# A change to a kernel

A Trainium2 kernel in raw Bass. Each change is traced through the code before it is run; then its result is given, and at the end why.

## The inputs

From the reference program:

~~~python
kernel_name = 'mk_recurrent_d2_jaxref_r8_3e0e69'
~~~

The reference program's inputs, by name, type and shape:

~~~text
L0_attn_x: float32 [8, 512, 128]
L0_attn_Wq: float32 [128, 128]
L0_attn_bq: float32 [128]
L0_attn_Wk: float32 [128, 128]
L0_attn_bk: float32 [128]
L0_attn_Wv: float32 [128, 128]
L0_attn_bv: float32 [128]
L0_attn_Wo: float32 [128, 128]
L0_attn_bo: float32 [128]
L0_ffn_ln_w: float32 [128]
L0_ffn_ln_b: float32 [128]
L0_ffn_router_w: float32 [128, 8]
L0_ffn_gate_w: float32 [8, 128, 256]
L0_ffn_up_w: float32 [8, 128, 256]
L0_ffn_down_w: float32 [8, 256, 128]
L0_ffn_sh_gate: float32 [128, 256]
L0_ffn_sh_up: float32 [128, 256]
L0_ffn_sh_down: float32 [256, 128]
L1_attn_W_in: float32 [128, 256]
L1_attn_conv_w: float32 [256, 1, 4]
L1_attn_conv_b: float32 [256]
L1_attn_W_x: float32 [256, 40]
L1_attn_W_dt: float32 [8, 256]
L1_attn_b_dt: float32 [256]
L1_attn_A_log: float32 [256, 16]
L1_attn_D: float32 [256]
L1_attn_W_out: float32 [256, 128]
L1_ffn_w_gate: int32 [384, 128]
L1_ffn_w_up: int32 [384, 128]
L1_ffn_w_down: int32 [128, 384]
~~~

## The kernel

This version passes the check below. Parts that the changes do not touch are left out, as marked.

~~~python
import concourse.bass as bass
from concourse import mybir
from contextlib import ExitStack
def attention_moe_mamba_ffn(nc, t, out):
    fp32 = mybir.dt.float32
    i32 = mybir.dt.int32
    u32 = mybir.dt.uint32
    ALU = mybir.AluOpType
    ACT = mybir.ActivationFunctionType
    X = mybir.AxisListType.X
    ds = bass.ds
    P = 128
    NB, L, D = t["x"].shape
    TPB = L // P
    NT = NB * TPB
    NE = t["router"].shape[1]
    I = t["gate"].shape[2]
# ... lines 18 to 21 left out
    KH = DI // P
# ... lines 23 to 31 left out
    with ctx:
        def sb(name, shape, dt=fp32):
            return ctx.enter_context(nc.sbuf_tensor(name, shape, dt))
        def sem(name):
            return ctx.enter_context(nc.semaphore(name))
# ... lines 37 to 41 left out
        x_all = sb("x_all", [P, NT, D])
# ... lines 43 to 50 left out
        psum = ctx.enter_context(nc.psum_tensor("psum", [P, 8, 512], fp32))
# ... lines 52 to 66 left out
        xn1T_all = vo_all[:, :, :].rearrange("p j d -> p (j d)")
# ... lines 68 to 83 left out
        ident = const[:, 0:P]
# ... lines 85 to 89 left out
        bank = [psum[:, i, :] for i in range(8)]
        s_passed = sem("waits_passed")
        def alone(eng):
            eng.sem_inc(s_passed, 1)
        s_w = sem("weights_loaded")
        s_we = sem("attention_and_expert_weights_loaded")
        s_lw = sem("layer1_weights_loaded")
        s_x = [sem(f"x_loaded_{i}") for i in range(NB)]
        s_amin = sem("p4_A_bounded")
        s_aexp = sem("p4_A_exp")
# ... lines 100 to 113 left out
        with ExitStack() as ph:
# ... lines 115 to 119 left out
            std = sb1("std", [P, 2, NT])
# ... lines 121 to 142 left out
            S = {n: sem("p1_" + n) for n in
                 ("xn", "z", "xT_ps", "zT_ps", "xnT", "nfT", "vo_ps", "vo", "logit_ps", "top", "half", "score",
                  "nf_ps", "xs")}
            s_dve = sem("p1_dve_step")
            s_var = sem("p1_variance_ready")
            s_std = sem("p1_std_ready")
            s_eps = sem("p1_eps_set")
            s_rs = sem("p1_rstd_ready")
            s_zero = sem("p1_zeros_ready")
            s_zd = sem("p1_slots_zeroed")
            s_ids = sem("p1_row_numbers_ready")
            s_ones = sem("p1_bv_ones")
            s_bvb = sem("p1_bv_broadcast")
            s_wvo = sem("p1_wvo_ps")
            s_wvo_sb = sem("p1_wvo_sb")
            s_vob = sem("p1_vo_bias_ready")
            s_oh = sem("p2_onehot_ready")
            s_cnt = sem("p2_counts_ps")
# ... lines 161 to 196 left out
            def _(pe):
                def turn_x(b):
                    pe.wait_ge(S["xn"], b + 1)
# ... lines 200 to 203 left out
                    ins.then_inc(S["xT_ps"], 1)
# ... lines 205 to 253 left out
            def _(act):
# ... lines 255 to 262 left out
                def turned_x(b):
                    act.wait_ge(S["xT_ps"], b + 1)
                    nc.scalar.activation(xnT_all[:, b * L:(b + 1) * L], bank[bX[b % 2]], ACT.Copy).then_inc(S["xnT"], 1)
                def turned_z(b):
                    act.wait_ge(S["zT_ps"], b + 1)
                    nc.scalar.activation(nfT_all[:, b * L:(b + 1) * L], bank[bZ[b % 2]], ACT.Identity,
                                         bias=cols[:, 3:4], scale=cols[:, 2:3]).then_inc(S["nfT"], 1)
# ... lines 270 to 300 left out
            def _(dve):
# ... lines 302 to 306 left out
                def norms(b):
                    dve.wait_ge(s_rs, 1)
                    for i in tiles(b):
                        ins = nc.vector.tensor_scalar(res_all[:, i, :], x_all[:, i, :], mean_r[:, i:i + 1],
                                                      rstd1[:, i:i + 1], ALU.subtract, ALU.mult)
                    ins.then_inc(S["xn"], 1)
# ... lines 313 to 320 left out
                def values(b):
                    dve.wait_ge(S["vo_ps"], b + 1)
                    nc.vector.tensor_tensor(vo_all[:, b * TPB:(b + 1) * TPB, :],
                                            bank[bV].rearrange("p (j d) -> p j d", d=D),
                                            vobias[:, None, :].to_broadcast([P, TPB, D]), ALU.add).then_inc(S["vo"], 1)
# ... lines 326 to 347 left out
                nc.vector.reciprocal(rstd1[:, :], std[:, 0, :]).then_inc(s_rs, 1)
# ... lines 349 to 387 left out
                dve.sem_inc(s_oh, 1)
# ... lines 389 to 416 left out
        with ExitStack() as ph:
# ... lines 418 to 437 left out
            S = {n: sem("p3_" + n) for n in names}
            s_sc = sem("p3_scattered")
            s_cr = sem("p3_credits_given")
            def at(b, n, c):
                return (b + 1) * names[n] + c
# ... lines 443 to 446 left out
            xT = over[:, 512:512 + 2 * P].rearrange("p (u s) -> p u s", s=P)
# ... lines 448 to 452 left out
            E = {n: sem("p4_" + n) for n in ("xT_ps", "xT", "gu_ps", "th", "ha", "hm", "hT_ps", "hT", "y_ps", "y")}
            s_in = [sem(f"p4_slots_loaded_{i}") for i in range(XN)]
            s_out = [sem(f"p4_rows_sent_{i}") for i in range(UN)]
# ... lines 456 to 461 left out
            def _(sp):
# ... lines 463 to 478 left out
                sp.dma_start(taps_b, t["conv_w"].rearrange("c k -> (c k)").rearrange("(a n) -> a n", a=1)
                             .to_broadcast([P, TAPS * DI])).then_inc(s_lw, 16)
# ... lines 481 to 484 left out
                for u in range(SLOT_TILES - XN):
                    sp.wait_ge(E["xT_ps"], u + 1)
# ... lines 487 to 489 left out
            def _(pool):
                for n, per in names.items():
                    pool.sem_inc(S[n], per)
# ... lines 493 to 505 left out
            def _(pe):
# ... lines 507 to 529 left out
                    def w(n, c):
                        pe.wait_ge(S[n], at(b, n, c))
# ... lines 532 to 583 left out
                def turn_x(u):
                    pe.wait_ge(s_in[u % XN], 16 * (u // XN + 1))
                    if u >= 2:
                        pe.wait_ge(E["xT"], u - 1)
                    else:
                        pe.wait_ge(S["u"], at(NB - 1, "u", TPB - 1 + u))
                    nc.tensor.transpose(bank[u % 2][:, 0:P], xs_t[:, u % XN, 0:D], ident).then_inc(E["xT_ps"], 1)
# ... lines 591 to 593 left out
                def up(u):
                    pe.wait_ge(E["xT"], u + 1)
# ... lines 596 to 602 left out
                def turn_h(u):
# ... lines 604 to 610 left out
                    for k in range(KI):
                        ins = nc.tensor.transpose(bank[4 + u % 2][:, k * P:(k + 1) * P],
                                                  hm[:, u % 2, k * P:(k + 1) * P], ident)
                    ins.then_inc(E["hT_ps"], 1)
                def dn(u):
# ... lines 616 to 618 left out
                    elif u == 1:
# ... lines 620 to 644 left out
            def _(act):
                def keys(b):
                    act.wait_ge(S["k_ps"], at(b, "k_ps", 1))
                    act.wait_ge(S["s_ps"], at(b, "s_ps", 0))
                    nc.scalar.activation(k_w[:, :], bank[6], ACT.Identity, bias=cols[:, 1:2]).then_inc(S["k_sb"], 1)
# ... lines 650 to 659 left out
                def round_(b, more):
                    def w(n, c):
                        act.wait_ge(S[n], at(b, n, c))
                    def probs(j):
# ... lines 664 to 667 left out
                        nc.scalar.activation(PR[:, j % 2, :], W[:, j % 2, :], ACT.Exp, bias=nbias[:, j:j + 1],
                                             scale=0.1, accum_out=rsum[:, j:j + 1]).then_inc(S["p"], 1)
                    def turned(j):
                        w("pT_ps", j + 1)
                        w("o_ps", j + 1 - 2)
                        nc.scalar.activation(PT[:, j % 2, :, :], bank[2 + j % 2].rearrange("p (c s) -> p c s", s=P),
                                             ACT.Copy).then_inc(S["pT_sb"], 1)
                    probs(0)
                    turned(0)
# ... lines 677 to 679 left out
                    turned(1)
# ... lines 681 to 684 left out
                    turned(2)
# ... lines 686 to 690 left out
                    turned(3)
# ... lines 692 to 700 left out
                def x_out(u):
                    act.wait_ge(E["xT_ps"], u + 1)
                    if u >= 2:
                        act.wait_ge(E["gu_ps"], u - 1)
                    nc.scalar.activation(xT[:, u % 2, :], bank[u % 2][:, 0:P], ACT.Copy).then_inc(E["xT"], 1)
# ... lines 706 to 729 left out
            def _(dve):
                def attended(b):
                    dve.wait_ge(S["rinv"], at(b, "rinv", 1))
                    dve.wait_ge(S["o_ps"], at(b, "o_ps", TPB))
                    nc.vector.tensor_tensor(attn_all[:, ds(b * TPB, TPB), :],
                                            bank[4].rearrange("p (j d) -> p j d", d=D),
                                            rinv[:, :, None].to_broadcast([P, TPB, D]), ALU.mult).then_inc(S["attn"], 1)
# ... lines 737 to 745 left out
                    def w(n, c):
                        dve.wait_ge(S[n], at(b, n, c))
# ... lines 748 to 816 left out
                def layer1_weights(k):
# ... lines 818 to 821 left out
                    elif k < 5:
# ... lines 823 to 826 left out
                    elif k < 7:
                        h = k - 5
                        nc.vector.tensor_scalar(W_outD[:, h, :], W_out[:, h, :], Dcol[:, h:h + 1], None, ALU.mult)
                    elif k < 10:
                        m = slice((k - 7) * 2 * P, (k - 6) * 2 * P)
                        nc.vector.tensor_scalar(wgu[:, m], wi[:, m], DEQUANT, None, ALU.mult)
                    elif k == 10:
                        nc.vector.tensor_scalar(wd[:, :, :].rearrange("p k d -> p (k d)"), wi[:, 2 * HID:3 * HID],
                                                0.5 * DEQUANT, None, ALU.mult)
                    elif k == 11:
# ... lines 837 to 842 left out
                        layer1_weights((u - 12) // 2)
        layer0.close()
        with ExitStack() as ph:
            def sb6(name, shape, dt=fp32):
                return ph.enter_context(nc.sbuf_tensor(name, shape, dt))
# ... lines 848 to 854 stand in the diff
            def B_pair(q):
                half = Bbc2 if q < NP // 2 else Bbc
                m = (2 * q) % (NS // 2)
                return half[:, m:m + 2, :]
            hring = xnT_all[:, :].rearrange("p (r n l) -> p r n l", n=2, l=L)
            dbx = nfT_all[:, :].rearrange("p (r n l) -> p r n l", n=2, l=L)
            dA = psum[:, 0:2 * RA, :].rearrange("p (r n) l -> p r n l", n=2)
# ... lines 862 to 868 stand in the diff
            tg = sb6("tg", [P, L])
            G1 = sb6("G1", [P, 2, L])
            ab = sb6("ab", [P, KH, L])
            rl = sb6("rl", [P, KH, L])
            lg = sb6("lg", [P, KH, L])
            e1 = sb6("e1", [P, KH, L])
            delta = sb6("delta", [P, 2, KH, L])
            du = sb6("du", [P, 2, KH, L])
            acc = sb6("acc", [P, 2, TPB, D])
            skip_sb = sb6("skip_sb", [P, 2, TPB, D])
            ts = sb6("ts", [P, len(ON_ACT), TPB, D])
            accP = sb6("accP", [P, TPB, D])
            ow = sb6("ow", [P, TPB, D])
            GROUPS = ((0,), (1, 2), (3, 4, 5, 6, 7))
            mean1 = sb6("mean1", [P, NT])
            var1 = sb6("var1", [P, NT])
            tmp1 = sb6("tmp1", [P, NT])
            std1 = sb6("std1", [P, NT])
            rs1 = sb6("rs1", [P, NT])
            eps1 = sb6("eps1", [P, 1])
            over = xnT_all[:, :]
            g_w = over[:, 4 * L:6 * L].rearrange("p (r l) -> p r l", l=L)
            sg = over[:, 6 * L:8 * L].rearrange("p (r l) -> p r l", l=L)
            xn1 = ts
            F = {n: sem("p5_" + n) for n in ("col", "si", "sg", "x1", "bn", "mv", "var", "std", "rs", "xn", "xT_ps", "xT")}
            s_moe = [sem(f"p5_gathered_{i}") for i in range(2)]
            s_set = sem("p6_zeros_set")
            s_bst = sem("p6_B_stored")
            s_bld = [sem(f"p6_B_loaded_{q}") for q in range(NP)]
            s_o = sem("p6_out_stored")
            names = {"xv_ps": KH, "yh": KH, "tc": KH, "xv": KH, "ff_ps": KF, "tf": KF, "fa": KF, "hf": KF,
                     "ssm_ps": 1, "ssm": 1, "C_ps": 1, "C": 1, "dn_ps": 1, "tg": 1, "G1": 1, "dt_ps": KH, "rl": KH,
                     "ey": 1, "lg": 1, "e1": 1, "corr": 1, "sp": 1, "delta": 1, "du": 1, "acc_ps": 1, "acc0": 1, "t": 1,
                     "ts": len(ON_ACT), "accP": len(ON_ACT),
                     "dA": 2 * NP, "dbx": 2 * NP, "scan": 2 * NP, "G": NS, "acc": len(ON_DVE) * TPB, "os": 1, "og": 1, "ow": 1}
            S = {n: sem("p6_" + n) for n in names}
            def at(b, n, c):
                return (b + 2) * names[n] + c
            bM, Gb = (4, 5), (6, 7)
            def drained(eng, b, n):
                if n < 0:
                    b, n = b - 1, n + NS
                if n in ON_ACT:
                    eng.wait_ge(S["ts"], at(b, "ts", ON_ACT.index(n) + 1))
                else:
                    eng.wait_ge(S["acc"], at(b, "acc", (ON_DVE.index(n) + 1) * TPB))
            def rounds(eng, round_):
                round_(-1, 1, scan=False, prep=True, ahead=True, end=False)
                round_(0, 0, scan=True, prep=True, ahead=True, end=False)
                with eng.Fori(0, (NB - 4) // 2) as r:
                    round_(r * 2 + 1, 1, scan=True, prep=True, ahead=True, end=True)
                    round_(r * 2 + 2, 0, scan=True, prep=True, ahead=True, end=True)
                round_(NB - 3, 1, scan=True, prep=True, ahead=True, end=True)
                round_(NB - 2, 0, scan=True, prep=True, ahead=False, end=True)
                round_(NB - 1, 1, scan=True, prep=False, ahead=False, end=True)
                round_(NB, 0, scan=False, prep=False, ahead=False, end=True)
            block = ph.enter_context(nc.Block())
            @block.sync
            def _(sp):
                def round_(b, p, scan, prep, ahead, end):
                    if prep:
# ... lines 930 to 933 left out
                    if end:
                        sp.wait_ge(S["ow"], at(b - 1, "ow", 1))
                        alone(sp)
                        sp.dma_start(out[ds(b - 1, 1)].rearrange("a (j p) d -> p (a j) d", p=P), ow[:, :, :])\
                            .then_inc(s_o, 16)
                    if prep:
                        sp.wait_ge(s_bst, (b + 3) * 16)
                        alone(sp)
                        for q in range(NP):
                            if not scan and q == NP // 2:
                                sp.wait_ge(F["sg"], NB)
                            sp.wait_ge(S["dbx"], at(b, "dbx", 2 * q + 2))
                            alone(sp)
                            sp.dma_start(B_pair(q), bt_dram[ds(b + 1, 1), 2 * q:2 * q + 2, :].to_broadcast([P, 2, L]))\
                                .then_inc(s_bld[q], 16)
                rounds(sp, round_)
                sp.wait_ge(s_o, 16 * (NB + 1))
            @block.gpsimd
            def _(pool):
                for n, per in names.items():
                    pool.sem_inc(S[n], 2 * per)
                pool.sem_inc(s_bst, 16)
                pool.sem_inc(s_o, 16)
                for b in range(NB):
                    if b >= 2:
                        pool.wait_ge(s_moe[b % 2], 16 * (b // 2))
                    pool.dma_start(res_all[:, b * TPB:(b + 1) * TPB, :],
                                   moe_dram[b * L:(b + 1) * L, :].rearrange("(j p) d -> p j d", p=P),
                                   accum_op=ALU.add).then_inc(s_moe[b % 2], 16)
                def round_(b, p, scan, prep, ahead, end):
                    def w(n, c):
                        pool.wait_ge(S[n], at(b + 1, n, c))
                    def sum_scaled(c, i):
                        pool.wait_ge(S["ts"], at(c, "ts", i + 1))
                        pool.wait_ge(S["accP"], at(c, "accP", i if i > 1 else 0))
                        if i == 1:
                            pool.wait_ge(S["og"], at(c - 1, "og", 1))
                        nc.gpsimd.tensor_tensor(accP[:, :, :], ts[:, 0, :, :] if i == 1 else accP[:, :, :],
                                                ts[:, i, :, :], ALU.add).then_inc(S["accP"], 2 if i == 1 else 1)
                    def output():
                        pool.wait_ge(S["acc"], at(b - 1, "acc", len(ON_DVE) * TPB))
                        pool.wait_ge(S["accP"], at(b - 1, "accP", len(ON_ACT)))
                        pool.wait_ge(s_o, b * 16)
                        nc.gpsimd.tensor_tensor(ow[:, :, :], acc[:, 1 - p, :, :], accP[:, :, :], ALU.add)\
# ... lines 978 to 980 left out
                        nc.gpsimd.tensor_tensor(ow[:, :, :], ow[:, :, :],
# ... lines 982 to 984 left out
                        nc.gpsimd.tensor_tensor(ow[:, :, :], ow[:, :, :], x_all[:, ds((b - 1) * TPB, TPB), :], ALU.add)\
                            .then_inc(S["ow"], 1)
                    def softplus_high():
                        w("lg", 1)
                        w("rl", KH)
                        w("delta", 0)
                        alone(pool)
                        nc.gpsimd.tensor_tensor(lg[:, :, :], lg[:, :, :], rl[:, :, :], ALU.add).then_inc(S["sp"], 1)
                    def softplus_low():
                        w("e1", 1)
                        nc.gpsimd.tensor_tensor(e1[:, :, :], ab[:, :, :], e1[:, :, :], ALU.add)\
                            .then_inc(S["corr"], 1)
                    def deltas():
                        w("sp", 1)
                        w("corr", 1)
                        pool.wait_ge(S["dA"], at(b, "dA", 0))
                        pool.wait_ge(S["du"], at(b, "du", 0))
                        nc.gpsimd.tensor_tensor(delta[:, 1 - p, :, :], e1[:, :, :], lg[:, :, :], ALU.add)\
                            .then_inc(S["delta"], 1)
                    def drives():
                        w("delta", 1)
                        w("xv", KH)
                        pool.wait_ge(S["dbx"], at(b, "dbx", 0))
                        nc.gpsimd.tensor_tensor(du[:, 1 - p, :, :], delta[:, 1 - p, :, :], xv[:, :, :], ALU.mult)\
                            .then_inc(S["du"], 1)
# ... lines 1010 to 1019 stand in the diff
                            if q == 6 and prep:
                                softplus_low()
                            if q == 7:
                                if prep:
                                    deltas()
                                sum_scaled(b, 1)
                            pool.wait_ge(s_bld[q], (b + 1) * 16)
                            for h in range(KH):
                                i = 2 * q + h
                                pool.wait_ge(S["scan"], at(b, "scan", i + 1 - R))
                                nc.gpsimd.tensor_tensor(dbx[:, i % R, :, :], B_pair(q),
                                                        du[:, p, h:h + 1, :].to_broadcast([P, 2, L]), ALU.mult)\
                                    .then_inc(S["dbx"], 1)
                        if prep:
                            drives()
# ... lines 1035 to 1040 stand in the diff
            def _(pe):
                def mm(o, l, r, start=True, stop=True):
                    return nc.tensor.matmul(o, l, r, start=start, stop=stop)
                def x_in(c, h):
                    if h == 0:
                        pe.wait_ge(S["hf"], at(c - 1, "hf", 0))
                    else:
                        pe.wait_ge(S["G1"], at(c - 1, "G1", 0))
                    for d in range(TAPS):
                        ins = mm(bank[bM[h]][:, d:L], W_taps[:, TAPS - 1 - d, h * P:(h + 1) * P],
                                 xn1T_all[:, ds(c * L, L - d)], d == 0, d == TAPS - 1)
                    ins.then_inc(S["xv_ps"], 1)
                def round_(b, p, scan, prep, ahead, end):
                    bS, bC, bD = (bM[1], bM[1], bM) if scan else (0, 1, (2, 3))
                    def w(n, c):
                        pe.wait_ge(S[n], at(b + 1, n, c))
                    def project(n):
                        if not scan:
                            return
                        q = n // 2
                        pe.wait_ge(S["scan"], at(b, "scan", 2 * q + 2))
                        drained(pe, b, n - 2)
                        for j in range(TPB):
                            for h in range(KH):
                                ins = mm(bank[Gb[n % 2]][:, j * P:(j + 1) * P],
# ... lines 1066 to 1068 left out
                    def ffn_up(k):
                        if prep:
# ... lines 1071 to 1074 left out
                        mm(bank[bM[0]], wgu[:, k * P:(k + 1) * P], xn1T_all[:, ds(b * L, L)])
                        mm(bank[bM[1]], wgu[:, HID + k * P:HID + (k + 1) * P], xn1T_all[:, ds(b * L, L)])\
                            .then_inc(S["ff_ps"], 1)
                    def ssm():
                        w("xv", KH)
                        for h in range(KH):
                            ins = mm(bank[bM[0]][0:RX, :], W_x[:, h, :], xv[:, h, :], h == 0, h == KH - 1)
                        ins.then_inc(S["ssm_ps"], 1)
                    def C_rows():
                        w("ssm", 1)
                        if scan:
                            w("acc0", 1)
                        for j in range(TPB):
                            ins = nc.tensor.transpose(bank[bC][:, j * P:(j + 1) * P],
                                                      ssmT[:, j * P:(j + 1) * P], ident)
                        ins.then_inc(S["C_ps"], 1)
                    def dt(h):
                        w("ssm", 1)
                        if h and scan:
# ... lines 1094 to 1101 left out
                    def ffn_down():
                        pe.wait_ge(S["hf"], at(b, "hf", KF))
                        for j in range(TPB):
                            for k in range(KF):
                                ins = mm(bank[bM[1]][:, j * P:(j + 1) * P], hff[:, k, j * P:(j + 1) * P], wd[:, k, :],
                                         k == 0, k == KF - 1)
                        ins.then_inc(S["dn_ps"], 1)
                    def first_preparation():
                        ssm()
                        dt(0)
                        dt(1)
                        turn(1)
                        turn(2)
                        skip()
# ... lines 1116 to 1124 stand in the diff
                    if scan and prep and not end:
                        pe.wait_ge(F["xT"], NB)
                    if prep and not scan:
                        first_preparation()
                        return
                    for q in range(NP):
                        if q:
                            project(2 * q - 2)
                            project(2 * q - 1)
                        if prep:
# ... lines 1135 to 1137 left out
                            elif q == 1:
# ... lines 1139 to 1141 left out
                        if scan:
                            if 2 <= q < 5:
                                ffn_up(q - 2)
                            elif q == 5:
                                ffn_down()
                        if q >= 6 and ahead:
                            x_in(b + 2, q - 6)
                    project(NS - 2)
                    project(NS - 1)
                def turn(i):
                    pe.wait_ge(F["xn"], i + 1)
                    if i >= 2:
                        pe.wait_ge(F["xT"], i - 1)
                    for j in range(TPB):
                        ins = nc.tensor.transpose(bank[Gb[i % 2]][:, j * P:(j + 1) * P], xn1[:, i % 4, j, :], ident)
                    ins.then_inc(F["xT_ps"], 1)
                pe.wait_ge(s_set, 1)
                turn(0)
                pe.wait_ge(F["xT"], 1)
                x_in(0, 0)
                x_in(0, 1)
                rounds(pe, round_)
            @block.scalar
            def _(act):
                nc.scalar.activation(std1[:, 0:1], b_dt[:, 0:1], ACT.Silu)
                def decays(b, p, q):
                    if q == 0:
                        act.wait_ge(S["delta"], at(b, "delta", 1))
                    for h in range(KH):
                        i = 2 * q + h
                        act.wait_ge(S["scan"], at(b, "scan", i + 1 - RA))
                        for k in range(2):
                            ins = nc.scalar.activation(dA[:, i % RA, k, 1:L], delta[:, p, h, 1:L], ACT.Exp,
                                                       scale=A[:, h, 2 * q + k:2 * q + k + 1])
                        ins.then_inc(S["dA"], 1)
                def gates(i):
                    act.wait_ge(s_moe[i % 2], 16 * (i // 2 + 1))
                    if i >= 2:
                        act.wait_ge(F["sg"], i - 1)
                    nc.scalar.activation(g_w[:, i % 2, :], res_all[:, i * TPB:(i + 1) * TPB, :]
                                         .rearrange("p j d -> p (j d)"), ACT.Silu).then_inc(F["si"], 1)
                def roots(g):
                    act.wait_ge(F["var"], g + 1)
                    c = slice(GROUPS[g][0] * TPB, (GROUPS[g][-1] + 1) * TPB)
                    nc.scalar.activation(std1[:, c], var1[:, c], ACT.Sqrt, bias=eps1[:, 0:1], scale=1.0 / D).then_inc(F["std"], 1)
                def turned(i):
                    act.wait_ge(F["xT_ps"], i + 1)
                    nc.scalar.activation(xn1T_all[:, i * L:(i + 1) * L], bank[Gb[i % 2]], ACT.Copy).then_inc(F["xT"], 1)
                def conv_silu(c, h):
                    act.wait_ge(S["xv_ps"], at(c, "xv_ps", h + 1))
                    act.wait_ge(S["xv"], at(c, "xv", h + 1 - KH))
                    nc.scalar.activation(tc_[:, h, :], bank[bM[h]], ACT.Tanh, bias=convb[:, h:h + 1])\
                        .then_inc(S["tc"], 1)
                    act.wait_ge(S["tc"], at(c, "tc", h + 1))
                    nc.scalar.activation(bank[bM[h]], bank[bM[h]], ACT.Identity, bias=convb[:, h:h + 1])\
                        .then_inc(S["yh"], 1)
                def scale_state(c, p, i):
                    n = ON_ACT[i]
                    act.wait_ge(S["G"], at(c, "G", n + 1))
                    act.wait_ge(S["C"], at(c, "C", 1))
                    act.wait_ge(S["accP"], at(c, "accP", max(i, 1) + 1 - len(ON_ACT)))
                    for j in range(TPB):
                        ins = nc.scalar.activation(ts[:, i, j, :], bank[Gb[n % 2]][:, j * P:(j + 1) * P], ACT.Copy,
                                                   scale=Cc[:, p, j, n:n + 1])
                    ins.then_inc(S["ts"], 1)
                def round_(b, p, scan, prep, ahead, end):
                    bS, bC, bD = (bM[1], bM[1], bM) if scan else (0, 1, (2, 3))
                    def w(n, c):
                        act.wait_ge(S[n], at(b + 1, n, c))
                    def ffn_tanh(k):
                        act.wait_ge(S["ff_ps"], at(b, "ff_ps", k + 1))
                        act.wait_ge(S["fa"], at(b, "fa", k))
                        nc.scalar.activation(tf[:, :], bank[bM[0]], ACT.Tanh, scale=0.5).then_inc(S["tf"], 1)
                    def ssm_out():
# ... lines 1216 to 1218 left out
                        nc.scalar.activation(ssmT[0:RX, :], bank[bM[0]][0:RX, :], ACT.Copy).then_inc(S["ssm"], 1)
                    def C_out():
                        w("C_ps", 1)
                        drained(act, b - 1, NS - 1)
                        drained(act, b - 1, NS - 2)
                        nc.scalar.activation(Cc[:, 1 - p, :, :],
                                             bank[bC].rearrange("p (j n) -> p j n", n=P)
                                             [:, :, RDT + NS:RX], ACT.Copy)\
                            .then_inc(S["C"], 1)
                    def abs_relu(h):
                        w("dt_ps", h + 1)
                        w("corr", 0)
                        w("lg", 0)
                        w("delta", 0)
                        nc.scalar.activation(ab[:, h, :], bank[bD[h]], ACT.Abs, bias=b_dt[:, h:h + 1])
                        nc.scalar.activation(rl[:, h, :], bank[bD[h]], ACT.Relu, bias=b_dt[:, h:h + 1])\
                            .then_inc(S["rl"], 1)
                    def exp_neg():
                        w("rl", KH)
                        nc.scalar.activation(ab[:, :, :], ab[:, :, :], ACT.Exp, scale=-1.0).then_inc(S["ey"], 1)
                    def ln_one_plus():
                        w("ey", 1)
                        w("delta", 0)
                        nc.scalar.activation(lg[:, :, :], ab[:, :, :], ACT.Ln, bias=1.0).then_inc(S["lg"], 1)
                    def one_plus():
                        w("ey", 1)
                        w("delta", 0)
                        nc.scalar.activation(e1[:, :, :], ab[:, :, :], ACT.Identity, bias=1.0).then_inc(S["t"], 1)
                    def one_minus():
                        w("t", 1)
                        nc.scalar.activation(e1[:, :, :], e1[:, :, :], ACT.Identity, bias=1.0, scale=-1.0)\
                            .then_inc(S["e1"], 1)
                    def skip_out():
                        w("acc_ps", 1)
                        act.wait_ge(S["acc"], at(b - 1, "acc", TPB))
                        nc.scalar.activation(skip_sb[:, 1 - p, :, :], bank[bS].rearrange("p (j d) -> p j d", d=D),
                                             ACT.Copy)\
                            .then_inc(S["acc0"], 1)
                    def gate_tanh():
                        act.wait_ge(S["dn_ps"], at(b, "dn_ps", 1))
                        act.wait_ge(S["G1"], at(b, "G1", 0))
                        nc.scalar.activation(tg[:, :], bank[bM[1]], ACT.Tanh).then_inc(S["tg"], 1)
                    def first_preparation():
                        ssm_out()
                        abs_relu(0)
                        abs_relu(1)
                        exp_neg()
# ... lines 1266 to 1281 stand in the diff
                    if prep and not scan:
                        first_preparation()
                        return
                    for q in range(NP):
# ... lines 1286 to 1293 stand in the diff
                        if scan and q == 5:
                            gate_tanh()
                        if not prep:
                            continue
                        if q == 0:
                            ssm_out()
                            skip_out()
                        elif q == 1:
                            C_out()
# ... lines 1303 to 1305 left out
                        elif q == 2:
                            ln_one_plus()
                        elif q == 3:
                            one_plus()
                            one_minus()
                        elif q == 6 and ahead:
                            conv_silu(b + 2, 0)
                        elif q == 7:
                            decays(b + 1, 1 - p, 0)
                            if ahead:
                                conv_silu(b + 2, 1)
                gates(0)
                roots(0)
                gates(1)
                turned(0)
# ... lines 1321 to 1323 left out
                conv_silu(0, 0)
                gates(5)
                conv_silu(0, 1)
                gates(6)
                gates(7)
                roots(1)
                rounds(act, round_)
            @block.vector
            def _(dve):
# ... lines 1333 to 1336 left out
                def residual(i):
                    dve.wait_ge(F["si"], i + 1)
                    if i >= 2:
                        dve.wait_ge(F["x1"], i - 1)
                    nc.vector.tensor_tensor(sg[:, i % 2, :], g_w[:, i % 2, :], rows_of(attn_all, i), ALU.mult)\
                        .then_inc(F["sg"], 1)
                    dve.wait_ge(F["sg"], i + 1)
                    nc.vector.tensor_tensor(rows_of(x_all, i), rows_of(x_all, i), sg[:, i % 2, :], ALU.add)\
                        .then_inc(F["x1"], 1)
                    dve.wait_ge(F["x1"], i + 1)
                    for j in range(i * TPB, (i + 1) * TPB):
                        ins = nc.vector.bn_stats(stats[:, j, :], x_all[:, j, :])
                    ins.then_inc(F["bn"], 1)
                linked = [0]
                def link(ins):
                    linked[0] += 1
                    ins.then_inc(F["mv"], 1)
                    dve.wait_ge(F["mv"], linked[0])
                def moments(g):
                    c = slice(GROUPS[g][0] * TPB, (GROUPS[g][-1] + 1) * TPB)
                    dve.wait_ge(F["bn"], GROUPS[g][-1] + 1)
                    me, mo = stats[:, c, 1], stats[:, c, 4]
                    nc.vector.tensor_tensor(tmp1[:, c], me, mo, ALU.subtract)
                    nc.vector.tensor_tensor(mean1[:, c], me, mo, ALU.add)
                    link(nc.vector.tensor_tensor(var1[:, c], stats[:, c, 2], stats[:, c, 5], ALU.add))
                    nc.vector.tensor_scalar(mean1[:, c], mean1[:, c], 0.5, None, ALU.mult)
                    link(nc.vector.tensor_tensor(tmp1[:, c], tmp1[:, c], tmp1[:, c], ALU.mult))
                    nc.vector.scalar_tensor_tensor(var1[:, c], tmp1[:, c], 0.25 * D, var1[:, c], ALU.mult, ALU.add)\
                        .then_inc(F["var"], 1)
                def norms(g):
                    c = slice(GROUPS[g][0] * TPB, (GROUPS[g][-1] + 1) * TPB)
                    dve.wait_ge(F["std"], g + 1)
                    nc.vector.reciprocal(rs1[:, c], std1[:, c]).then_inc(F["rs"], 1)
                    dve.wait_ge(F["rs"], g + 1)
                    for i in GROUPS[g]:
                        if i >= 4:
                            dve.wait_ge(F["xT_ps"], i - 3)
                        for j in range(TPB):
                            k = i * TPB + j
                            ins = nc.vector.tensor_scalar(xn1[:, i % 4, j, :], x_all[:, k, :], mean1[:, k:k + 1],
                                                          rs1[:, k:k + 1], ALU.subtract, ALU.mult)
                        ins.then_inc(F["xn"], 1)
                def round_(b, p, scan, prep, ahead, end):
                    def w(n, c):
                        dve.wait_ge(S[n], at(b + 1, n, c))
                    def ws(n, c):
                        dve.wait_ge(S[n], at(b, n, c))
                    def scans(q):
                        if not scan:
                            return
                        for h in range(KH):
                            i = 2 * q + h
                            ws("dA", i + 1)
                            ws("dbx", i + 1)
                            ws("G", 2 * (q + 1 - 2))
                            nc.vector.tensor_tensor_scan(hring[:, i % R, :, :].rearrange("p n l -> p (n l)"),
                                                         dA[:, i % RA, :, :].rearrange("p n l -> p (n l)"),
                                                         dbx[:, i % R, :, :].rearrange("p n l -> p (n l)"),
                                                         0.0, ALU.mult, ALU.add).then_inc(S["scan"], 1)
                    def add_state(b, p, m):
# ... lines 1397 to 1402 left out
                        for j in range(TPB):
                            if i:
                                dve.wait_ge(S["acc"], at(b, "acc", (i - 1) * TPB + j + 1))
                            nc.vector.scalar_tensor_tensor(acc[:, p, j, :], bank[Gb[m % 2]][:, j * P:(j + 1) * P],
# ... lines 1407 to 1409 left out
                    def conv_gate(h):
                        if h == 0:
                            w("acc_ps", 0)
                            w("du", 0)
                        w("yh", h + 1)
                        nc.vector.scalar_tensor_tensor(xv[:, h, :], tc_[:, h, :], 1.0, bank[bM[h]],
                                                       ALU.add, ALU.mult).then_inc(S["xv"], 1)
                    def first_columns():
                        w("C", 1)
                        w("acc0", 1)
                        w("rl", KH)
                        nc.vector.memset(dA[:, :, :, 0:1], 0.0).then_inc(F["col"], 1)
                    def softplus_high():
                        w("lg", 1)
                        w("rl", KH)
                        nc.vector.tensor_tensor(lg[:, :, :], lg[:, :, :], rl[:, :, :], ALU.add).then_inc(S["sp"], 1)
                    def softplus_low():
                        w("e1", 1)
                        nc.vector.tensor_tensor(e1[:, :, :], ab[:, :, :], e1[:, :, :], ALU.add).then_inc(S["corr"], 1)
                    def deltas():
                        w("sp", 1)
                        w("corr", 1)
                        nc.vector.tensor_tensor(delta[:, 1 - p, :, :], e1[:, :, :], lg[:, :, :], ALU.add)\
                            .then_inc(S["delta"], 1)
                    def drives():
                        w("delta", 1)
                        nc.vector.tensor_tensor(du[:, 1 - p, :, :], delta[:, 1 - p, :, :], xv[:, :, :], ALU.mult)\
                            .then_inc(S["du"], 1)
# ... lines 1438 to 1448 stand in the diff
                        dve.wait_ge(S["og"], at(b - 1, "og", 0))
                        nc.vector.scalar_tensor_tensor(G1[:, p, :], tg[:, :], 1.0, bank[bM[1]], ALU.add, ALU.mult)\
                            .then_inc(S["G1"], 1)
                    def first_preparation():
                        conv_gate(0)
                        residual(4)
                        conv_gate(1)
                        residual(5)
                        norms(1)
# ... lines 1458 to 1466 stand in the diff
                    if prep and not scan:
                        first_preparation()
                        return
                    for q in range(NP):
                        scans(q)
                        if scan and 3 <= q < 6:
                            ffn_hidden(q - 3)
                        if q == 0:
                            if prep:
                                conv_gate(0)
                                conv_gate(1)
                            if end:
                                for m in (NS - 2, NS - 1):
                                    if m in ON_DVE:
                                        add_state(b - 1, 1 - p, m)
                        elif scan:
                            for m in (2 * q - 2, 2 * q - 1):
                                if m in ON_DVE:
                                    add_state(b, p, m)
                        if scan and q == 6:
# ... lines 1487 to 1489 left out
                norms(0)
# ... lines 1491 to 1527 left out
~~~

## The check

Each version is built for the chip and then run in the instruction-level simulator with its race detector on. The run must end, and the outputs must be finite and agree with the reference within bounds. A version can fail by a data race, a semaphore race, a deadlock, NaN or inf, wrong values, a read of memory that it has not written, or a refusal by the build. The simulator fills memory that was never written with NaN and refuses most reads of bytes that still belong to an earlier tile. The race detector takes semaphore waits and drains, with what follows from them, as order. Queue order serves between TensorE's matmuls and transposes, except in the row-tile case below; on another engine it does not order a compute instruction's write after an earlier compute instruction's read, whatever the distance. It also counts as data races, when nothing orders them, two engines on one PSUM bank and 32-partition quadrant, reads included; two matmuls from different row tiles of one tiling mode into one bank and quadrant; and two Pool instructions in which different Q7 cores both read or both write the same 16 partitions, the cores being counted from each operand's start partition. A wait on an engine's compute instruction covers its earlier compute instructions. Most reads of SBUF or PSUM bytes last written under another tensor's name are refused, padding included.

## Change 1, to the kernel above

~~~diff
--- before.py
+++ after.py
@@ -848,7 +848,7 @@
             NP = NS // 2
             R = 4
             RA = 2
-            ON_ACT = (5, 7, 9, 15)
+            ON_ACT = (5, 7, 9, 11, 15)
             ON_DVE = tuple(n for n in range(NS) if n not in ON_ACT)
             Bbc = attn_all[:, :, :].rearrange("p j d -> p (j d)").rearrange("p (n l) -> p n l", l=L)
             Bbc2 = nf_all[:, :, :].rearrange("p j d -> p (j d)").rearrange("p (n l) -> p n l", l=L)
@@ -862,7 +862,6 @@
             tc_ = sb6("tconv", [P, KH, L])
             xv = sb6("xv", [P, KH, L])
             tf = sb6("tf", [P, L])
-            fa = sb6("fa", [P, L])
             hff = sb6("hff", [P, KF, L])
             ssmT = sb6("ssmT", [P, L])
             Cc = sb6("Cc", [P, 2, TPB, NS])
@@ -1010,10 +1009,10 @@
                     if scan:
                         pool.wait_ge(S["du"], at(b, "du", 1))
                         for q in range(NP):
-                            if q == 1 and end:
-                                sum_scaled(b - 1, 2)
+                            if q in (1, 2) and end:
+                                sum_scaled(b - 1, q + 1)
                             if q == 3 and end:
-                                sum_scaled(b - 1, 3)
+                                sum_scaled(b - 1, 4)
                                 output()
                             if q == 5 and prep:
                                 softplus_high()
@@ -1035,6 +1034,7 @@
                     elif end:
                         sum_scaled(b - 1, 2)
                         sum_scaled(b - 1, 3)
+                        sum_scaled(b - 1, 4)
                         output()
                 rounds(pool, round_)
             @block.tensor
@@ -1116,9 +1116,9 @@
                         C_rows()
                         pe.wait_ge(F["xT"], 2)
                         x_in(b + 2, 0)
-                        x_in(b + 2, 1)
                         turn(3)
                         turn(4)
+                        x_in(b + 2, 1)
                         turn(5)
                         turn(6)
                         turn(7)
@@ -1266,16 +1266,16 @@
                         ln_one_plus()
                         one_plus()
                         one_minus()
+                        skip_out()
+                        C_out()
                         turned(1)
                         turned(2)
-                        skip_out()
-                        C_out()
                         roots(2)
                         decays(b + 1, 1 - p, 0)
                         conv_silu(b + 2, 0)
-                        conv_silu(b + 2, 1)
                         turned(3)
                         turned(4)
+                        conv_silu(b + 2, 1)
                         turned(5)
                         turned(6)
                         turned(7)
@@ -1286,8 +1286,8 @@
                         if scan and q + 1 < NP:
                             decays(b, p, q + 1)
                         if q == 0 and end:
-                            scale_state(b - 1, 1 - p, 3)
-                        if scan and 3 <= q < 6:
+                            scale_state(b - 1, 1 - p, 4)
+                        if scan and 3 <= q < 7:
                             scale_state(b, p, q - 3)
                         if scan and 2 <= q < 5:
                             ffn_tanh(q - 2)
@@ -1438,11 +1438,11 @@
                     def ffn_hidden(k):
                         ws("tf", k + 1)
                         ws("hf", k)
-                        nc.vector.scalar_tensor_tensor(fa[:, :], tf[:, :], 1.0, bank[bM[0]], ALU.add, ALU.mult)\
+                        ws("dn_ps", 0)
+                        nc.vector.scalar_tensor_tensor(hff[:, k, :], tf[:, :], 1.0, bank[bM[0]], ALU.add, ALU.mult)\
                             .then_inc(S["fa"], 1)
                         ws("fa", k + 1)
-                        ws("dn_ps", 0)
-                        nc.vector.scalar_tensor_tensor(hff[:, k, :], fa[:, :], 0.5, bank[bM[1]], ALU.mult, ALU.mult)\
+                        nc.vector.scalar_tensor_tensor(hff[:, k, :], hff[:, k, :], 0.5, bank[bM[1]], ALU.mult, ALU.mult)\
                             .then_inc(S["hf"], 1)
                     def gate():
                         ws("tg", 1)
@@ -1458,9 +1458,9 @@
                         residual(6)
                         residual(7)
                         moments(2)
-                        first_columns()
                         softplus_high()
                         softplus_low()
+                        first_columns()
                         deltas()
                         drives()
                         norms(2)
~~~

### Trace

**Step 1. Hunks in order.**
1. `ON_ACT` gains 11. It sets the `ts` slot count, `names["ts"]`, `names["accP"]`, `names["acc"]`, and the branches in `drained`.
2. Buffer `fa` goes. Semaphore `S["fa"]` stays.
3. Pool: sums 2 and 3 of b-1 at q = 1, 2; sum 4 and `output()` at q = 3.
4. Pool, last round: adds sum 4.
5. PE first preparation: `x_in(b + 2, 1)` (bank 5) goes after `turn(4)`.
6. ACT first preparation: `skip_out`, `C_out` before `turned(1)`, `turned(2)`; `conv_silu(b + 2, 1)` after `turned(4)`.
7. ACT rounds: state index 4 at q = 0, indices 0..3 at q = 3..6.
8. DVE `ffn_hidden`: intermediate in `hff[:, k]`, `dn_ps` wait first.
9. DVE first preparation: `first_columns` after the two softplus steps.

**Step 2. Space and names.** `ts` goes from 4 to 5 slots of TPB·D fp32. `bank[...]` viewed as `(j d)` makes TPB·D = 512 = L, so it grows 2 KiB; `fa` [P, L] frees 2 KiB. The net is zero. No printed line still uses the buffer `fa`. `xn1 = ts` uses slots 0..3 only (`i % 4`). Slot 4 is first written by `scale_state(0, .., 4)` and read after it.

**Step 3. Does each scaled state meet its projection?** At ACT q = 3, 4, 5, 6 the states are n = 5, 7, 9, 11. PE at loop q runs `project(2 * q - 1)`: 5, 7, 9, 11. State 15 is projected after the loop and scaled at q = 0 of the next round. `act.wait_ge(S["G"], at(c, "G", n + 1))` guards each. DVE at q = 6 takes only m = 10, since 11 left `ON_DVE`, so no state is counted twice.

**Step 4. Does PE overwrite bank 7 while ACT reads state 11?** `project(13)` calls `drained(pe, b, 11)`, now the branch `at(b, "ts", 4)`. Index 3 is the fourth increment of the batch, so the wait ends after ACT's read. `project(1)` calls `drained(pe, b, -1)`, giving batch b-1, n = 15, `at(b-1, "ts", 5)`. In round 0 that is 1·5 + 5 = 10, the credit given by Pool (2·5). In round 1 it is 15, reached by index 4 of batch 0 at ACT q = 0. The bank is safe.

**Step 5. `ts` reuse and `accP` counts.** Pool increments by 2, 1, 1, 1, which totals 5 = `len(ON_ACT)`. `scale_state` waits `max(i, 1) + 1 - 5`: i = 0, 1 gives -3, i = 2 gives -2, i = 3 gives -1, i = 4 gives 0. Those are counts 2, 2, 3, 4, 5 of the previous batch, the sums that read these slots. First trip, c = 0, i = 0: 10 - 3 = 7, covered by credit 10. Middle trip, b = 3, i = 3: ACT at q = 6 wants four counts of batch 2, which Pool gives at q = 2 of round 3. Last round, b = NB: ACT q = 0 scales index 4 and Pool runs sums 2, 3, 4 and then `output()`, whose wait is count 5. Every count lands.

**Step 6. Deadlock in a steady round?** ACT q = 6: `decays(7)` needs scans 13 and 14, which DVE does at its q = 6 with G at 10 (projections to 9) and dA from ACT q = 5. Then `scale_state(b, p, 3)` needs `project(11)`: scan 12 from DVE q = 5, and `drained` on 9, which is ts 3 from ACT q = 5. PE does `project(11)` before `x_in(b + 2, 0)`, and ACT scales before `conv_silu(b + 2, 0)`. PE q = 7 `project(13)` needs ts 4, given by then. Pool's sum 3 at q = 2 needs ts 4 of b-1, done at q = 6 of the earlier round. Pool's sum 4 at q = 3 needs ts 5, given at ACT q = 0. No cycle appears.

**Step 7. `Cc` overwritten under a reader?** `C_out` writes `Cc[:, 1 - p]` after `drained` on states 15 and 14 of b-1. The wait ts 5 covers ACT's earlier reads, state 11 among them. `acc` is 11·TPB at state 14, `ON_DVE`'s last index. The opening lines of `add_state` are left out; the printed part counts by `i`, consistent with 11 entries.

**Step 8. `hff` in place.** Could the first write hit `hff[:, k]` while PE reads the previous batch? `ws("dn_ps", 0)` now stands before it, and `ffn_down` increments `dn_ps` on its last matmul. In round 0 it waits for 2, the credit. The second instruction waits `ws("fa", k + 1)`, ordering both the read and the overwrite. Each instruction has one SBUF tensor and one PSUM tensor, so VectorE's limit of one PSUM input, per the Trainium skill's PSUM page, holds. `tf` is released by `fa` after its only reader. PE reads `hff` only after `hf` at KF. The value is still 0.5·(tanh + 1)·gate·up. `ffn_up`'s own waits are left out, and both semaphores keep their increments at the same bank reads.

**Step 9. First preparation, b = -1: does the new order hang?** PE: `turn(1)` needs xn 2; `turn(2)` needs xn 3 and xT 1, from `norms(1)` and the early `turned(0)`. Neither needs `turned(1)`. Then `skip()` (body left out) and `C_rows`, which waits only `ssm` without scan. So ACT's `skip_out` and `C_out` can proceed before `turned(1)`. PE next waits xT 2, given by `turned(1)`, and does `x_in(1, 0)`.

DVE: `first_columns` waits C, acc0 and rl, all from ACT instructions now before `turned(1)`. `roots(2)` waits var 3, from `moments(2)`, earlier on DVE. `decays(0, .., 0)` waits delta, which DVE issues before `norms(2)`. `norms(2)` then needs std 3 from `roots(2)`, already past, and xT_ps 1..4 for i = 4..7.

PE `turn(3)` needs xn 4 and xT 2; `turn(4)` needs xn 5 and xT 3. Neither needs `conv_silu(1, 1)`. ACT `turned(3)`, `turned(4)` precede `conv_silu(1, 1)`, matching PE's `turn(4)` then `x_in(1, 1)`. `turn(5)` needs xT 4 and `turn(6)` xT 5, both given. The two queues agree.

**Step 10. Banks there.** `x_in(1, 1)` writes bank 5, whose last reader was `conv_gate(1)`; `ssm()` waited xv KH first. The `first_columns` memset of banks 0..3 waits the reads of bank 1 (C), bank 0 (acc0) and banks 2, 3 (rl). Could ACT's `decays` overlap the memset? `decays` waits delta, and `deltas()` still follows `first_columns` on DVE, so that wait covers the memset. The scan's read of column 0 follows through dA. `softplus_high` and `softplus_low` keep their waits on lg, rl and e1.

**Step 11. Weighing.** No fault was found. The riskiest access is `project(13)` writing bank 7 after ACT's read of state 11, closed by `eng.wait_ge(S["ts"], at(b, "ts", ON_ACT.index(n) + 1))`. Next is the early write of `hff`, closed by the moved `ws("dn_ps", 0)`. The remaining doubt lies in the left-out bodies of `skip`, `ffn_up` and `add_state`. The forecast is that the version will pass.

Verdict before the run: it passes the check (chance of passing: 88 in 100).

### Result

The version passed the check. It also gave the right result on a Trainium2 chip.

## Why change 1 passed

A near version failed with a data race:

~~~text
PsumBankConflict: PSUM bank conflict (core 0): Activation WRITE(psum) and the earlier DVE WRITE(psum) both use PSUM bank 0, partitions 0-31, and nothing orders them: the earlier instruction is DVE instruction #577 and engine Activation is only synchronized with DVE instructions through #576.
Prior Instruction I-7872 : DVE Memset wait:S[p6_rl]>=6 out=[dt.float32@psum_set:[[4096, 128], [512, 4]]] mode=Const constant=0  update:S[p5_col]++1
Current Instruction I-6810 : ACT Activation wait:S[p6_scan]>=31 out=[dt.float32@psum_set+1:[[4096, 128], [1, 511]]] in=[dt.float32@delta_set+1:[[2048, 128], [1, 511]], 0, dt.float32@A_set:[[32, 128], [1, 1]], 0] func=ActivationFunctionType.Exp 
~~~

From that version to this one (the hunks that bear on the fault; 13 others are left out):

~~~diff
--- before.py
+++ after.py
@@ -1273,15 +1265,16 @@
                         exp_neg()
                         ln_one_plus()
-                        w("ey", 1)
-                        nc.scalar.activation(e1[:, :, :], ab[:, :, :], ACT.Identity, bias=1.0).then_inc(S["e1"], 1)
-                        roots(2)
+                        one_plus()
+                        one_minus()
                         skip_out()
                         C_out()
+                        turned(1)
                         turned(2)
+                        roots(2)
                         decays(b + 1, 1 - p, 0)
                         conv_silu(b + 2, 0)
-                        conv_silu(b + 2, 1)
                         turned(3)
                         turned(4)
+                        conv_silu(b + 2, 1)
                         turned(5)
                         turned(6)
@@ -1471,25 +1459,19 @@
                         residual(7)
                         moments(2)
-                        dve.wait_ge(F["xT_ps"], 2)
-                        nc.vector.tensor_copy(xn1T_all[:, L:2 * L], bank[Gb[1]]).then_inc(F["xT1"], 1)
                         softplus_high()
                         softplus_low()
+                        first_columns()
                         deltas()
-                        first_columns()
+                        drives()
                         norms(2)
-                        drives()
-                        first_drive()
                     if prep and not scan:
                         first_preparation()
                         return
                     for q in range(NP):
-                        if q == 0 and not end:
-                            conv_gate(0)
-                            conv_gate(1)
                         scans(q)
                         if scan and 3 <= q < 6:
                             ffn_hidden(q - 3)
                         if q == 0:
-                            if prep and end:
+                            if prep:
                                 conv_gate(0)
                                 conv_gate(1)
~~~

The new order could most easily have broken at the memset of column 0 of `dA`, in PSUM banks 0 to 3. DVE clears it in `first_columns`, and ACT then writes columns 1 to L-1 of the same banks in `decays(b + 1, 1 - p, 0)`. That first `decays` waits only `S["delta"]` and a `scan` value that Pool's credit already meets: at(0, "scan", -1) = 31 against 32. So the only DVE order ACT gets is what `delta` covers.

In this version `first_columns()` stands before `deltas()`, and a wait on an engine's compute instruction covers its earlier compute instructions. The `delta` wait therefore covers the memset, whose own waits on `C`, `acc0` and `rl` cover ACT's reads of the four banks.

The near version calls `deltas()` first. Its message names the DVE Memset with `wait:S[p6_rl]>=6` as instruction #577, and ACT as synchronized only through #576, likely the `deltas` instruction. The ACT Exp then writes bank 0, partitions 0-31. The columns differ, but the rule goes by bank and quadrant. The PSUM page states it, and the message confirms the pair. The other hazards close too: five `ts` and `accP` counts match, and `dn_ps` guards the early `hff` write.

The trace in hindsight. The forecast was right. Step 10 decided it: "`first_columns` memset of banks 0..3" and "`deltas()` still follows `first_columns` on DVE" are exactly the order that the near version lacks. Recounted: `accP` goes 2, 3, 4, 5; `project(1)` in round 0 waits 1·5 + 5 = 10 against credit 10; `ON_DVE` has 16 - 5 = 11 entries. Step 11 ranked `project(13)` as the riskiest access, while the near run points to the memset. Step 7 rested partly on the left-out opening of `add_state`, step 8 on the waits of `ffn_up`, step 9 on `skip`. The pass settles those doubts for the simulator.

To carry over. When a PSUM memset moves among instructions of one engine, check that it still precedes the instruction whose semaphore the next engine on those banks waits for. Disjoint columns do not help, since the conflict is counted by bank and 32-partition quadrant.
